# A change to a kernel

A Trainium2 kernel in raw Bass. Each change is traced through the code before it is run; then its result is given, and at the end why.

## The inputs

From the reference program:

~~~python
kernel_name = 'mk_flamingo_gated_d1_seqx_r8_9073a9'
~~~

The reference program's inputs, by name, type and shape:

~~~text
x: float32 [32, 64, 512]
ctx_4096: float32 [32, 64, 512]
g_xattn: float32 [1]
g_ffn: float32 [1]
L0_xattn_Wq: float32 [4096, 512]
L0_xattn_Wk: float32 [1024, 512]
L0_xattn_Wv: float32 [1024, 512]
L0_xattn_Wd: float32 [512, 4096]
L0_ffn_gate_w: float32 [1792, 512]
L0_ffn_gate_su: float32 [1792, 4]
L0_ffn_gate_sv: float32 [4, 512]
L0_ffn_up_w: float32 [1792, 512]
L0_ffn_up_su: float32 [1792, 4]
L0_ffn_up_sv: float32 [4, 512]
L0_ffn_down_w: float32 [512, 1792]
L0_ffn_down_su: float32 [512, 4]
L0_ffn_down_sv: float32 [4, 1792]
~~~

## The kernel

This version passes the check below. Parts that the changes do not touch are left out, as marked.

~~~python
from contextlib import ExitStack
import concourse.bass as bass
from concourse import mybir
F32 = mybir.dt.float32
F32R = mybir.dt.float32r
ALU = mybir.AluOpType
ACT = mybir.ActivationFunctionType
AX = mybir.AxisListType
P = 128
B, S, D = 32, 64, 512
T = B * S
TT = T // P
KC = D // P
HKV, G, DK = 8, 4, 128
C = 256
NCH = T // C
CB = C // S
CT = C // P
NU = HKV * NCH
HS = S // 2
NR = 2 * G
LR = S + HS
I = 1792
NJ = I // P
NP = 3 * NJ
R = 4
NTB = D // HS
SCALE = float(DK) ** -0.5
MASKED = -3.0e38
EPS = 1e-5
NB = 2
BT = T // (2 * NB)
NHP = HKV * G // 2
NV, NK = NCH, HKV // 2
Q0 = NV + NK
NQ = Q0 + NB * NHP
NW = NQ - NV
NF = NB * NJ
def bass_flamingo_gated_block(nc, x, ctx_t, g_xattn, g_ffn, w1, wq, wd, wf, sf_l, sf_r, out):
    with ExitStack() as es:
        flamingo(nc, es, x, ctx_t, g_xattn, g_ffn, w1, wq, wd, wf, sf_l, sf_r, out)
def flamingo(nc, es, x, ctx_t, g_xattn, g_ffn, w1, wq, wd, wf, sf_l, sf_r, out):
    base = 16512
    def at(kib, name, shape, dt=F32):
        return nc.alloc_sbuf_tensor_at(name, shape, dt, offset=base + int(kib * 1024))
    def sem(name):
        return es.enter_context(nc.semaphore(name))
    def f32(ap):
        return ap.bitcast(F32)
    def f32r(ap):
        return ap.bitcast(F32R)
    kd = nc.dram_tensor("k_scratch", [HKV, NCH, P, C], F32).ap()
    vd = nc.dram_tensor("v_scratch", [HKV, NCH, P, CT, DK], F32).ap()
    qd = nc.dram_tensor("q_scratch", [HKV, NCH, P, 2, CB, 2, S], F32).ap()
    ed = nc.dram_tensor("ffn_eff_scratch", [NP, P, D], F32).ap()
    td = nc.dram_tensor("x2_scratch", [TT // 2, 2, NTB, HS, NTB // 4, HS], F32).ap()
# ... lines 57 to 109 left out
    X = at(23, "X", [P, TT, D])
# ... lines 111 to 139 left out
    banks = es.enter_context(nc.psum_tensor("bank", [P, 8, 512], F32))
# ... lines 141 to 186 left out
    LOADS = [0, 1, 2, 3, *range(1, NCH)]
    E_GAP = (NV - 1, NV)
    E_AT = {q: m for m, q in enumerate(q for q in range(NQ) if q not in E_GAP)}
    E_MOVE = E_AT[NV + 1]
    STATS = {q: m for m, q in enumerate((0, 3, 5, 7, 11, 15, 19, 23))}
    APPLY, COLUMNS, X_SPLIT = ({q + n: m for q, m in STATS.items()} for n in range(1, 4))
    WD_FIRST = range(NQ - 8, NQ - 4)
    WV_ORDER = (0, 4, 3, 2, 1, 5, 6)
    def c_load(j):
        return j + 3 if j else 0
    def c_buffer(i):
        return c_raw[i % 2] if i else c_first
    def by_block(ap):
        return ap.rearrange("p k (b h s) -> p k h b s", h=2, s=HS)
    def rows_of(ap):
        return ap.rearrange("p k (b s) -> p k b s", s=HS)
    V_BUFFER = (0, 1, 0, 1, 0, 0, 0, 0)
    def v_stored(q):
        return V_BUFFER[:q].count(V_BUFFER[q])
    def wq_pair(w):
        n = (w - NK) % NHP
        return n // 2, n % 2
    def w_buffer(w):
        return w if w < 2 else 2 + w % 2
    def block_of(q):
        return (q - Q0) // NHP
    def result(q, e, half):
        if q < NV:
            return v_st[V_BUFFER[q]][:, 4 * e:4 * e + 4, half, :]
        if q < Q0:
            return kq[q % 2][:, e, :, half * P:(half + 1) * P]
        return q_st[q % 2][:, :, 2 * half:2 * half + 2, e, :]
    def split(q, ap):
        if q < Q0:
            return ap.rearrange("p (n c) -> p n c", n=4)
        return ap.rearrange("p (n c s) -> p n c s", n=4, c=2)
    NWD = NU // 4
    def second(u):
        return u % (NU // 2) // 4, 4 * (u // (NU // 2)) + u % 4
    def o_buffer(u):
        return 2 if u == 1 else u % 2
    def last_unit(m):
        return NU // 2 * (m // 4) + NU // 2 - 4 + m % 4
    NPAIR = NU // 2
    def output_bank(i):
        if i >= 2 * NU - 4:
            return 4 + i - (2 * NU - 4)
        if i == 2 * NU - 5:
            return 2
        if i < 2:
            return 1 - i
        return 6 if i % 4 == 1 else (3 * (i // 4) + i % 4 + (i % 4 == 0)) % 2 ^ 1
    def output_before(i):
        n = 3 * (i // 4) + (0, 0, 1, 2)[i % 4] - 2
        return 4 * (n // 3) + (0, 2, 3)[n % 3]
    def score_bank(u):
        return 5 if u in (1, 3) else u - 2 if u in (4, 5) else 6 + u % 2
    def prob_of(p):
        return prob[p % 2 if p >= 2 else 2 + p]
    def pt_of(p):
        return pt[p % 2 if p >= 2 else 2 + p]
    def key_block(u, half, b):
        at = b * S + half * HS if second(u)[1] < NCH // 2 else half * P + b * HS
        return k_sb[u % 2][:, at:at + HS]
    def value_bank(u):
        return 4 if u < 2 or u >= NU - 2 else 2
    def value_columns(u):
        return slice(u % 2 * G * S, (u % 2 + 1) * G * S)
    WD_LATE = {2 * k: (k, (0, 1)) for k in range(2, NWD)}
    WD_EARLY = {2 * k + 1: (k, (0, 1, 2, 3) if k == 1 else (2, 3)) for k in range(1, NWD)}
# ... lines 257 to 260 left out
    F_FIRST = NPAIR - 2
    def d_buffer(n):
        return 0 if n % 2 == 0 else 1 if n < 13 else 2
    def down_bank(n, k):
        return 4 + k % 4 if n < NF - 1 else (0, 1, 3, 4, 2, 5, 6, 7)[k]
    def ffn_tile(n, k):
        return 2 * (4 * (n // NJ) + k % 4) + k // 4
    block = es.enter_context(nc.Block())
    @block.sync
    def _(sp):
        def load_c(i):
            if 3 <= i < 6:
                sp.wait_ge(a_chi, i - 1)
                sp.wait_ge(c_split, i - 2)
            if i >= 6:
                sp.wait_ge(g_cl, 3 * (i - 4))
            sp.dma_start(c_buffer(i)[:, :, :], ctx_t[LOADS[i]]).then_inc(d_c[i % 2], 16)
        def store_k(c):
            for n in range(4):
                sp.wait_ge(a_k, 4 * c + n + 1)
                sp.dma_start(kd[:, c].rearrange("h p t -> p h t")[:, 2 * n:2 * n + 2, :],
                             k_st[:, 2 * n:2 * n + 2, :]).then_inc(d_ko[n], 16)
        def load_w1(part):
            i, j = W1_PARTS[part]
            to = wk_raw[:, i:j, :] if i < HKV else wv_raw[:, i - HKV:j - HKV, :]
            sp.dma_start(to, w1[i:j].rearrange("n p d -> p n d")).then_inc(d_w1[part], 16)
        def load_x(m):
            if m:
                sp.wait_ge(p_xt, 2 * m)
            sp.dma_start(x_st[:, :, :], x[2 * m:2 * m + 2].rearrange("n p d -> p n d")).then_inc(d_x, 16)
        def load_w(w):
            if w < 2:
                sp.wait_ge(v_wvl, 7)
                sp.wait_ge(d_vo[1], 16 * 2)
            elif w < 4:
                sp.wait_ge(p_p[3], NV)
            else:
                sp.wait_ge(g_wa, 3 * (w - 1))
            if w < NK:
                raw = w1[2 * w:2 * w + 2].rearrange("e p d -> p e d")
            else:
                g, ep = wq_pair(w)
                raw = wq[g][:, ep * 2 * D:(ep + 1) * 2 * D].rearrange("p (e d) -> p e d", e=2)
            sp.dma_start(w_raw[w_buffer(w)][:, :, :], raw).then_inc(d_wq[w % 2], 16)
        def load_lr(m):
            if m:
                sp.wait_ge(v_lr, 2 * m)
            if m == E_MOVE:
                sp.wait_ge(v_e, m)
            sp.dma_start(el_raw[m >= E_MOVE][:, :], sf_l[m]).then_inc(d_lr, 16)
            sp.dma_start(er_raw[m >= E_MOVE][:, :], sf_r[m]).then_inc(d_lr, 16)
        def load_e(m):
            if m:
                sp.wait_ge(v_e, m)
            if m == E_MOVE:
                sp.wait_ge(p_p[3], NV)
            sp.dma_start(e_raw[m >= E_MOVE][:, :], wf[m]).then_inc(d_e, 16)
        def store_e(m):
            sp.wait_ge(v_e, m + 1)
            sp.dma_start(ed[m], e_eff[:, :]).then_inc(d_eo, 16)
        def store_q(q):
            sp.wait_ge(a_c11, q + 1)
            sp.wait_ge(v_c22, q + 1)
            sp.wait_ge(v_c21, q + 1)
            sp.wait_ge(v_c12, q + 1)
            if q < NV:
                sp.dma_start(vd[:, q].rearrange("h p t d -> p h (t d)"),
                             v_st[V_BUFFER[q]][:, :, :, :].rearrange("p h t d -> p h (t d)")).then_inc(d_vo[V_BUFFER[q]], 16)
                return
            w = q - NV
            if w < NK:
                for e in range(2):
                    sp.dma_start(kd[2 * w + e, NCH // 2:].rearrange("a p t -> p a t"),
                                 kq[q % 2][:, e, :, :]).then_inc(d_kq[w % 2], 16)
                return
            b, (g, ep) = block_of(q), wq_pair(w)
            sp.dma_start(qd[g, 4 * b:4 * b + 4, :, ep].rearrange("a p c e s -> p a (c e s)"),
                         q_st[q % 2][:, :, :, :, :].rearrange("p a c e s -> p a (c e s)")).then_inc(d_qo[w % 2], 16)
        def load_wd(k):
            if k:
                sp.wait_ge(g_wd, 4 * k)
            sp.dma_start(wd_raw[:, :, :], wd[k % HKV].rearrange("p (e d) -> p e d", e=G)).then_inc(d_wd, 16)
        def load_X(n):
            sp.dma_start(X[:, 4 * n:4 * n + 4, :], x[4 * n:4 * n + 4].rearrange("n p d -> p n d")).then_inc(d_X, 16)
        def load_q_k(u):
            g, c = second(u)
            last = (c // 4) * NHP + 2 * g + 1
            if u >= 2:
                sp.wait_ge(p_st, u - 1)
            for n in (last - 1, last):
                sp.wait_ge(d_qo[n % 2], 16 * (n // 2 + 1))
            sp.dma_start(q_sb[u % 2][:, :, :, :, :].rearrange("p a c e s -> p (a c e s)"),
                         qd[g, c].rearrange("p a c e s -> p (a c e s)")).then_inc(d_q[u % 2], 16)
            sp.dma_start(k_sb[u % 2][:, :], kd[g, c]).then_inc(d_k[u % 2], 16)
        def load_v(u):
            g, c = second(u)
            if u >= 2:
                sp.wait_ge(p_o, u - 1)
            sp.dma_start(v_sb[u % 2][:, :, :], vd[g, c]).then_inc(d_v[u % 2], 16)
        sp.dma_start(c_first[:, :2, :], ctx_t[0][:, :2, :]).then_inc(d_c0, 16)
        load_w1(0)
        sp.dma_start(c_first[:, 2:, :], ctx_t[0][:, 2:, :]).then_inc(d_c1, 16)
        for part in range(1, 5):
            load_w1(part)
        load_c(1)
        for part in range(5, len(W1_PARTS)):
            load_w1(part)
        load_c(2)
        sp.dma_start(graw[:, 0:1], g_xattn[None, :].to_broadcast([P, 1])).then_inc(d_g, 16)
        sp.dma_start(graw[:, 1:2], g_ffn[None, :].to_broadcast([P, 1])).then_inc(d_g, 16)
        load_c(3)
        store_k(0)
        load_x(0)
        load_lr(0)
        load_e(0)
        load_c(4)
        store_k(1)
        load_c(5)
        store_k(2)
        store_k(3)
        def quad_dmas(q):
            w = q - NV
            m = E_AT[q] if q in E_AT else 0
            if q:
                store_q(q - 1)
            if m:
                store_e(m - 1)
                load_e(m)
            if q + 6 < len(LOADS):
                load_c(q + 6)
            if q in E_AT and m + 1 < NP:
                load_lr(m + 1)
            if q in (NV - 4, NV - 3):
                load_w(q - NV + 4)
            if w == 0:
                load_w(2)
            if 0 <= w and w + 3 < NW:
                load_w(w + 3)
            if q in COLUMNS and COLUMNS[q] < 7:
                load_x(COLUMNS[q] + 1)
        for q in range(NQ):
            if q == NQ - 2:
                load_q_k(2)
                load_q_k(3)
            quad_dmas(q)
            if q == NQ - 3:
                load_wd(1)
            if q == NQ - 1:
                load_q_k(4)
                load_q_k(5)
                store_q(q)
                store_e(NP - 1)
                load_v(2)
                load_v(3)
                load_q_k(6)
                load_q_k(7)
            if q == Q0 + NHP:
                sp.wait_ge(p_p[3], Q0 + NHP)
                load_wd(0)
            if q in range(Q0 + NHP + 1, Q0 + NHP + 3):
                load_X(q - Q0 - NHP - 1)
            if q == Q0 + NHP + 8:
                sp.wait_ge(v_xlo, 8)
                for n in range(4):
                    sp.wait_ge(d_ko[n], 16 * NCH // 2)
                sp.wait_ge(d_vo[0], 16 * V_BUFFER.count(0))
                sp.wait_ge(d_vo[1], 16 * V_BUFFER.count(1))
                for n in range(2):
                    sp.wait_ge(d_kq[n], 16 * NK)
                for u in range(2):
                    load_q_k(u)
                    load_v(u)
        def turn_columns(m):
            t = xt2[m >= 4]
            sp.wait_ge(v_xt2, m + 1)
            for a in range(4):
                sp.dma_start(td[m, :, :, :, a, :].rearrange("p b i j -> i (p b) j"),
                             t[a * HS:(a + 1) * HS, :, :].rearrange("i p (b j) -> i (p b) j", j=HS)).then_inc(d_xt2, 16)
            sp.wait_ge(d_xt2, 64 * (m + 1))
            if m:
                sp.wait_ge(v_x2lo, m if m <= 4 else 2 * m - 4)
            for n, (p, half) in enumerate(((1, 0), (0, 0), (0, 1), (1, 1))):
                sp.dma_start(xb2[:, n, :, :],
                             td[m, p, 8 * half:8 * half + 8].rearrange("(k b) i a j -> (b i) k (a j)", b=4)).then_inc(d_xb2, 16)
        def load_f(n):
            j = n % NJ
            if n:
                sp.wait_ge(g_fw, 3 * n)
            sp.dma_start(f_raw[:, :, :], ed[3 * j:3 * j + 2].rearrange("n p d -> p n d")).then_inc(d_f, 16)
        def load_down(n):
            if n:
                sp.wait_ge(g_dn, n)
            sp.dma_start(dn_raw[:, :], ed[3 * (n % NJ) + 2]).then_inc(d_dn, 16)
        for p in range(3, NPAIR):
# ... lines 455 to 459 left out
            if p == 4:
# ... lines 461 to 463 left out
                load_X(3)
            if p % 2 == 1 and p // 2 + 1 < NWD:
                load_wd(p // 2 + 1)
            if p == NPAIR - 4:
                sp.wait_ge(d_eo, 16 * NP)
                for n in range(2):
                    sp.wait_ge(d_qo[n], 16 * NB * NHP // 2)
# ... lines 471 to 493 left out
    def _(pe):
        def three_pass(to, pairs, start=True, stop=True, onto=False):
            n = 0
            for (ah, al), (bh, bl) in pairs:
                for a, b in ((ah, bh), (ah, bl), (al, bh)):
                    last = pe.matmul(to, a, b, start=(start and n == 0), stop=(stop and n == 3 * len(pairs) - 1),
                                     skip_group_check=onto)
                    n += 1
            return last
        def keys(c):
# ... lines 504 to 507 left out
            for h in range(HKV):
                to = bank[h // 2][:, (h % 2) * C:(h % 2 + 1) * C]
                if c == 0:
                    pe.wait_ge(v_wk, h + 1)
                if h % 2 == 0 and c:
                    pe.wait_ge(a_k, 4 * c + h // 2 - 3)
                pairs = [((wk_hi[:, h, k, :], wk_lo[:, h, k, :]), (c_hi[p][:, k, :], c_lo[p][:, k, :]))
                         for k in range(KC)]
                if c == 0 and h == 0:
                    pe.wait_ge(v_c0, 1)
                    three_pass(to, pairs[:2], stop=False)
# ... lines 519 to 524 left out
        def columns(m):
            for p in range(2):
                pe.wait_ge(a_xn, 2 * m + p + 1)
                if m:
                    pe.wait_ge(a_xt, 2 * m + p - 1)
                for k in range(KC):
                    last = pe.transpose(f32r(bank[4 + p][:, k * P:(k + 1) * P]), x_cols[:, p, k * P:(k + 1) * P],
                                        ident_r[:, :])
                last.then_inc(p_xt, 1)
        def effective(m):
            pe.wait_ge(v_lr, 2 * (m + 1))
            pe.wait_ge(a_lr, 2 * (m + 1))
            if m:
                pe.wait_ge(v_e, m)
            pe.matmul(bank[7][:, :], el[:96, :], er[:96, :], start=True, stop=True).then_inc(p_e, 1)
# ... lines 540 to 542 left out
        def product(q, n, to, a, b, onto=False):
            w, s = q - NV, q % 4
            if q < NV:
                pairs = [((cc[:, s, 0, b, k, :], cc[:, s, 1, b, k, :]), (wv_hi[:, a, k, :], wv_lo[:, a, k, :]))
                         for k in range(2)]
                out = bank[to][:, :]
            else:
                right = cc if q < Q0 else xc[block_of(q)]
                pairs = [((wa_hi[w % 2][:, a, k, :], wa_lo[w % 2][:, a, k, :]),
                          (right[:, :, 0, b, k, :], right[:, :, 1, b, k, :])) for k in range(2)]
                out = bank[to][:, :].rearrange("p (s t) -> p s t", s=4)
            three_pass(out, pairs, start=not onto, onto=onto).then_inc(p_p[n], 1)
        def quad(q):
            if q == 0:
                pe.wait_ge(v_wvl, 7)
                pe.wait_ge(a_k, 4 * NCH // 2 - 3)
            else:
                pe.wait_ge(a_c11, q)
            if q < NV:
                pe.wait_ge(a_ch, 3 * (q + 1))
                pe.wait_ge(g_cl, 3 * (q + 1))
            else:
                pe.wait_ge(a_wa, 3 * (q - NV + 1))
                pe.wait_ge(g_wa, 3 * (q - NV + 1))
            if q >= Q0:
                pe.wait_ge(a_xhi, 4 * (block_of(q) + 1))
                pe.wait_ge(v_xlo, 4 * (block_of(q) + 1))
            product(q, 1, 0, 0, 0)
            if q:
                pe.wait_ge(v_t2, q)
            else:
                pe.wait_ge(a_k, 4 * NCH // 2 - 2)
            product(q, 6, 1, 4, 4)
            if q:
                pe.wait_ge(v_c12, q)
            else:
                pe.wait_ge(a_k, 4 * NCH // 2 - 1)
            product(q, 5, 2, 3, 3)
            if q in COLUMNS:
                columns(COLUMNS[q])
            if q:
                pe.wait_ge(v_c21, q)
            else:
                pe.wait_ge(a_k, 4 * NCH // 2)
            product(q, 4, 3, 2, 6)
            pe.wait_ge(a_s1, q + 1)
            product(q, 2, 0, 1, 1, onto=True)
            pe.wait_ge(v_t1, q + 1)
            product(q, 7, 1, 5, 5, onto=True)
            if q in E_AT:
                effective(E_AT[q])
            pe.wait_ge(a_s5, q + 1)
            product(q, 3, 2, 6, 2, onto=True)
        def scores(u):
# ... lines 597 to 608 left out
            if u >= 8:
                pe.wait_ge(v_turn, u - 1)
            if u >= 8 and u % 2 == 0:
                pe.wait_ge(v_y, 2 * u - 10)
            columns = bank[score_bank(u)][:, :G * LR].rearrange("p (a e s) -> p a e s", a=2, e=2)
# ... lines 614 to 620 left out
        def weighted_values(u):
            pe.wait_ge(v_pt, u // 2 + 1)
            pe.wait_ge(d_v[u % 2], 16 * (u // 2 + 1))
            if u == 0:
                pe.wait_ge(v_turn, 4)
                pe.wait_ge(v_e, NP)
            elif u == 2:
                pe.wait_ge(v_turn, 6)
            if u and u % 2 == 0:
                pe.wait_ge(v_o, 2 * u)
            if u == NU - 2:
# ... lines 632 to 634 left out
            for half in range(2):
                for b in range(CB):
                    rows = slice(b * HS, (b + 1) * HS)
                    to = bank[value_bank(u) + b][:, value_columns(u)].rearrange("p (e s) -> p e s", e=G)
                    last = pe.matmul(to[:, :, half * HS:], v_sb[u % 2][rows, half, :],
                                     turned[rows, :, S:] if half else turned[rows, :, :S],
                                     start=not half, stop=bool(half), skip_group_check=True)
            last.then_inc(p_o, 1)
        def output(i):
# ... lines 644 to 654 left out
            elif i < 4:
                pe.wait_ge(v_y, i - 1)
            elif i < 2 * NU - 5 and i % 4 == 1:
                pe.wait_ge(v_turn, min((i + 7) // 2, NU - 2) + 1)
            elif i < 2 * NU - 5:
# ... lines 660 to 695 left out
        def ffn_product(n, number, to, a, b, onto=False):
            blk = n // NJ
            lo = x2_lo_last[:, :, 0] if blk == 1 and b == 6 else x2_lo[blk][:, :, b]
            three_pass(bank[to][:, :].rearrange("p (s t) -> p s t", s=4),
                       [((wf_hi[:, a, k, :], wf_lo[:, a, k, :]), (x2_hi[blk][:, :, b, k, :], lo[:, :, k, :]))
                        for k in range(2)], start=not onto, onto=onto).then_inc(p_f[number], 1)
        def gate_up(n):
            if n % NJ == 0:
# ... lines 704 to 766 left out
    def _(a):
        def chi(c):
            a.wait_ge(d_c[c % 2], 16 * ((c + 1) // 2))
            if c >= 2:
                a.wait_ge(p_k, 4 * (c - 1))
            a.activation(c_hi[c % 2][:, :, :], c_buffer(c)[:, :, :], ACT.Copy).then_inc(a_chi, 1)
        def wv_hi_of(n):
            k = WV_ORDER[n]
            if k < 3:
                part = {0: 0, 1: 2, 2: 6}[k]
                a.wait_ge(d_w1[5 + part // 2], 16)
                raw = wv_raw[:, part:part + 2, :]
            else:
                a.wait_ge(v_ws, 4)
                raw = wvs[:, k - 3, :, :]
            a.activation(wv_hi[:, k, :, :], raw, ACT.Copy).then_inc(a_wvh, 1)
        def keys_out(c):
            for n in range(4):
                a.wait_ge(p_k, 4 * c + n + 1)
                if c:
                    a.wait_ge(d_ko[n], 16 * c)
                a.activation(k_st[:, 2 * n:2 * n + 2, :], bank[n][:, :].rearrange("p (h t) -> p h t", h=2),
                             ACT.Copy).then_inc(a_k, 1)
                if 1 <= c <= 2 and 4 * (c - 1) + n < 7:
                    wv_hi_of(4 * (c - 1) + n)
        def c_combinations(j):
            s, raw = j % 4, by_block(c_buffer(c_load(j))[:, :, :])
            if j == 0:
                a.wait_ge(d_c0, 16)
                a.wait_ge(d_c1, 16)
            else:
                a.wait_ge(d_c[c_load(j) % 2], 16 * ((c_load(j) + 1) // 2))
            a.wait_ge(g_ct, 4 * (j + 1))
            if 1 <= j <= 3:
                a.wait_ge(p_k, 4 * NCH // 2)
                if j == 3:
                    for n in range(4):
                        a.wait_ge(d_ko[n], 16 * NCH // 2)
            if j >= 4:
                a.wait_ge(p_p[3], j - 3)
            a.activation(rows_of(cc[:, s, 0, 0:2, :, :].rearrange("p n k t -> p (n k) t")), raw[:, :, 0],
                         ACT.Copy).then_inc(a_ch, 1)
            a.activation(rows_of(cc[:, s, 0, 2, :, :]), raw[:, 2:, 1], ACT.Copy).then_inc(a_ch, 1)
            a.activation(cc[:, s, 0, 3:7, :, :], ct[:, :, :, :], ACT.Copy).then_inc(a_ch, 1)
        def apply1(m):
            a.wait_ge(g_nm, m + 1)
            for p in range(2):
                a.activation(x_st[:, p, :], x_st[:, p, :], ACT.Identity, bias=shift[:, p:p + 1],
                             scale=rstd[:, p:p + 1]).then_inc(a_xn, 1)
        def x_columns(m):
            a.wait_ge(p_xt, 2 * m + 1)
            if m:
                a.wait_ge(v_xlo, m)
            a.activation(xb[:, 1:3, :, :], bank[4][:, :].rearrange("p (n k t) -> p n k t", n=2, k=2),
                         ACT.Copy).then_inc(a_xt, 1)
            a.wait_ge(p_xt, 2 * m + 2)
            a.activation(xb[:, 0:4:3, :, :], bank[5][:, :].rearrange("p (n k t) -> p n k t", n=2, k=2),
                         ACT.Copy).then_inc(a_xt, 1)
        def x_hi(m):
            a.wait_ge(g_t, 4 * (m + 1))
            if m < 2:
                a.wait_ge(v_wvl, 7)
                a.wait_ge(p_k, 4 * NCH // 2)
                a.wait_ge(g_cl, 3)
            else:
                a.wait_ge(p_p[3], NV if m < 4 else Q0)
            a.activation(xc[m // 4][:, m % 4, 0, :, :, :], xb[:, 1:8, :, :], ACT.Copy).then_inc(a_xhi, 1)
        def left_hi(w):
            p, raw, sums = w % 2, w_raw[w_buffer(w)], ws[w_buffer(w)]
            a.wait_ge(d_wq[p], 16 * (w // 2 + 1))
            if w == 0:
                a.wait_ge(g_cl, 3 * NCH)
            elif w == 1:
                a.wait_ge(p_p[3], NV)
            else:
                a.wait_ge(p_p[3], NV + w - 1)
            a.activation(wa_hi[p][:, 0:2, :, :].rearrange("p n k d -> p (n k d)"), raw[:, 0, :],
                         ACT.Copy).then_inc(a_wa, 1)
            a.activation(wa_hi[p][:, 2, :, :].rearrange("p k d -> p (k d)"), raw[:, 1, D // 2:],
                         ACT.Copy).then_inc(a_wa, 1)
            a.wait_ge(g_s, 4 * (w + 1))
            a.activation(wa_hi[p][:, 3:7, :, :], sums[:, :, :, :], ACT.Copy).then_inc(a_wa, 1)
        def lr_hi(m):
            a.wait_ge(d_lr, 32 * (m + 1))
            if m:
                a.wait_ge(p_e, m)
            a.activation(el[:, :], el_raw[m >= E_MOVE][:, :], ACT.Copy).then_inc(a_lr, 1)
            a.activation(er[:, :], er_raw[m >= E_MOVE][:, :], ACT.Copy).then_inc(a_lr, 1)
        def quad(q):
            w = q - NV
            if -1 <= w < NW - 1 and q < NQ - 1:
                left_hi(w + 1)
            a.wait_ge(p_p[1], q + 1)
            if q:
                a.wait_ge(v_t2, q)
            a.activation(s1[:, :], bank[0][:, :], ACT.Copy).then_inc(a_s1, 1)
            if q == 0:
                lr_hi(0)
            a.wait_ge(p_p[5], q + 1)
            if q:
                a.wait_ge(v_c22, q)
            a.activation(s5[:, :], bank[2][:, :], ACT.Copy).then_inc(a_s5, 1)
            if q in X_SPLIT:
                x_hi(X_SPLIT[q])
            if q in COLUMNS:
                x_columns(COLUMNS[q])
            a.wait_ge(p_p[2], q + 1)
            if 2 <= q < NV:
                a.wait_ge(d_vo[V_BUFFER[q]], 16 * v_stored(q))
            if q == NV:
                a.wait_ge(d_vo[0], 16 * V_BUFFER.count(0))
            if 2 <= w < NK + 2:
                a.wait_ge(d_kq[w % 2], 32 * (w // 2))
            if w >= NK + 2:
                a.wait_ge(d_qo[w % 2], 16 * ((w - NK) // 2))
            a.activation(result(q, 0, 0), split(q, bank[0][:, :]), ACT.Copy).then_inc(a_c11, 1)
            if q + 2 < NCH:
                c_combinations(q + 2)
            if q + 1 in E_AT:
                lr_hi(E_AT[q + 1])
            if q in APPLY:
                apply1(APPLY[q])
            if q == NQ - 2:
                exponentials(0)
        def output_hi(k, e):
            if e == 0:
                a.wait_ge(d_wd, 16 * (k + 1))
                if k >= 2:
                    a.wait_ge(p_y, 8 * (k - 1))
                if k == 1:
                    a.wait_ge(p_p[3], NQ)
                    a.wait_ge(v_e, NP)
            a.activation(wd_hi[k % 2][:, e, :], wd_raw[:, e, :], ACT.Copy).then_inc(a_wd, 1)
        def exponentials(p):
            a.wait_ge(g_sub, 2 * p + 2)
            a.activation(prob_of(p)[:, :, :], prob_of(p)[:, :, :], ACT.Exp, scale=SCALE).then_inc(a_exp, 1)
        def out_hi(u):
            a.wait_ge(p_o, u // 2 * 2 + 2)
            if u % 2:
                a.wait_ge(v_o, 2 * u)
            if u >= 2:
                a.wait_ge(p_y, 2 * u - 2)
            for n in range(2):
                a.activation(o_hi[u % 2][:, :, n * P:(n + 1) * P].rearrange("p e (b s) -> p b e s", b=2),
                             banks[:, value_bank(u) + 2 * n:value_bank(u) + 2 * n + 2, value_columns(u)].rearrange(
                                 "p b (e s) -> p b e s", e=G), ACT.Copy).then_inc(a_o, 1)
        def apply2(m):
            a.wait_ge(g_nm, 8 + m + 1)
            if m:
                a.wait_ge(v_xt2, m)
            for p in range(2):
                a.activation(xn2[:, p, :], X[:, 2 * m + p, :], ACT.Identity, bias=shift[:, p:p + 1],
                             scale=rstd[:, p:p + 1]).then_inc(a_xn2, 1)
        def x2_hi_of(m):
            blk, s = m // 4, m % 4
            if m < 4:
                a.wait_ge(g_t2, 4 * (m + 1))
            else:
                a.wait_ge(v_x2s, 4 * (m - 3))
            if m == 4:
                a.wait_ge(p_y, 2 * NU)
            if m == 7:
                a.wait_ge(p_yf, 8 * 12)
            a.activation(x2_hi[blk][:, s].rearrange("p n k t -> p (n k) t"),
                         xb2[:, 1:8, :, :].rearrange("p n k t -> p (n k) t"), ACT.Copy).then_inc(a_x2hi, 1)
        def gate_up_hi(n, part):
            if part == 0:
                a.wait_ge(d_f, 16 * (n + 1))
                if n:
                    a.wait_ge(p_f[2], n)
                a.activation(wf_hi[:, 0:2, :, :].rearrange("p n k d -> p (n k d)"), f_raw[:, 0, :],
                             ACT.Copy).then_inc(a_fw, 1)
            if part == 1:
                if n:
                    a.wait_ge(p_f[4], n)
                a.activation(wf_hi[:, 2, :, :].rearrange("p k d -> p (k d)"), f_raw[:, 1, D // 2:],
# ... lines 943 to 948 left out
        def down_hi(n):
            a.wait_ge(d_dn, 16 * (n + 1))
            if 0 < n < NF - 1:
                a.wait_ge(p_yf, 8 * n)
            a.activation(dn_hi[n == NF - 1][:, :], dn_raw[:, :], ACT.Copy).then_inc(a_dn, 1)
        def d_hi_of(n, half):
            a.wait_ge(v_m, 2 * n + half + 1)
            if n >= 2:
                a.wait_ge(p_yf, 8 * (n - 1))
            if n == 13:
                a.wait_ge(v_x2lo, 12)
            a.activation(d_hi[d_buffer(n)][:, half, :], bank[2 * half][:, :], ACT.Copy).then_inc(a_d, 1)
        def scaled(k):
            n = NF - 2
            a.wait_ge(p_yf, 8 * n + k + 1)
            if k == 5:
                a.wait_ge(v_m, 2 * NF - 1)
            elif k == 6:
                a.wait_ge(v_f12, NF)
            else:
                a.wait_ge(g_c22, NF)
                a.wait_ge(v_f21, NF)
            a.activation((f1, ft1, ft2)[k - 5][:, :], bank[down_bank(n, k)][:, :], ACT.Copy,
                         scale=tg[:, 1:2]).then_inc(a_yf, 1)
# ... lines 973 to 1057 left out
    def _(v):
        def c0_lo(half):
            part = slice(2 * half, 2 * half + 2)
            v.wait_ge(a_chi if half else a_c0, 1)
            v.tensor_tensor(c_lo[0][:, part, :], c_first[:, part, :], f32(c_hi[0][:, part, :]),
                            ALU.subtract).then_inc(v_c1 if half else v_c0, 1)
        def wv_sums():
            for part in range(5, 9):
                v.wait_ge(d_w1[part], 16)
            v.wait_ge(a_w1, HKV)
            v.wait_ge(v_wk, HKV)
            a11, a12, a21, a22 = (wv_raw[:, 2 * n:2 * n + 2, :] for n in range(4))
            v.tensor_tensor(wvs[:, 0], a21, a22, ALU.add).then_inc(v_ws, 1)
            v.tensor_tensor(wvs[:, 2], a11, a21, ALU.subtract).then_inc(v_ws, 1)
            v.wait_ge(v_ws, 1)
            v.tensor_tensor(wvs[:, 1], wvs[:, 0], a11, ALU.subtract).then_inc(v_ws, 1)
            v.wait_ge(v_ws, 3)
            v.tensor_tensor(wvs[:, 3], a12, wvs[:, 1], ALU.subtract).then_inc(v_ws, 1)
        def wv_lo_of(n):
            k = WV_ORDER[n]
            raw = wv_raw[:, {0: 0, 1: 2, 2: 6}[k]:{0: 2, 1: 4, 2: 8}[k], :] if k < 3 else wvs[:, k - 3, :, :]
            v.wait_ge(a_wvh, n + 1)
            v.wait_ge(v_ws, 4)
            v.tensor_tensor(wv_lo[:, k, :, :], raw, f32(wv_hi[:, k, :, :]), ALU.subtract).then_inc(v_wvl, 1)
        def ln_bn(rows):
            for p in range(2):
                v.bn_stats(bn[:, p, :], rows(p)).then_inc(v_bn, 1)
        def ln_moments(n):
            v.wait_ge(v_bn, 2 * n + 2)
            if 1 <= n <= 12:
                v.wait_ge(g_nm, n)
            for p in range(2):
                v.bn_aggr(moments[:, p, :], bn[:, p, :]).then_inc(v_ln, 1)
            v.wait_ge(v_ln, 2 * n + 2)
            v.tensor_scalar(veps[:, :], moments[:, :, 1], EPS, None, ALU.add).then_inc(v_eps, 1)
            if n < 12:
                v.tensor_scalar(neg_mean[:, :], moments[:, :, 0], -1.0, None, ALU.mult).then_inc(v_nm, 1)
        def stats1(m):
            v.wait_ge(d_x, 16 * (m + 1))
            ln_bn(lambda p: x_st[:, p, :])
        def x_lo(m):
            v.wait_ge(a_xhi, m + 1)
            to = xc[m // 4][:, m % 4]
            v.tensor_tensor(to[:, 1], xb[:, 1:8, :, :], f32(to[:, 0]), ALU.subtract).then_inc(v_xlo, 1)
        def lr_lo(m):
            v.wait_ge(a_lr, 2 * (m + 1))
            n = m >= E_MOVE
            for to, raw, part in ((el, el_raw[n], slice(64, 96)), (er, er_raw[n], slice(32, 64))):
                v.tensor_tensor(to[part, :], raw[part, :], f32(to[part, :]), ALU.subtract).then_inc(v_lr, 1)
        def effective(m):
            v.wait_ge(p_e, m + 1)
            v.wait_ge(d_e, 16 * (m + 1))
            if m:
                v.wait_ge(d_eo, 16 * m)
            v.tensor_tensor(e_eff[:, :], bank[7][:, :], e_raw[m >= E_MOVE][:, :], ALU.mult).then_inc(v_e, 1)
        def quad(q):
            w = q - NV
            if q:
                v.wait_ge(v_c12, q)
            v.wait_ge(p_p[6], q + 1)
            v.wait_ge(a_s1, q + 1)
            v.tensor_tensor(t1[:, :], bank[1][:, :], s1[:, :], ALU.add).then_inc(v_t1, 1)
            if q == 0:
                lr_lo(0)
            if q in APPLY:
                if q - 1 not in X_SPLIT:
                    stats1(APPLY[q])
                ln_moments(APPLY[q])
            if q - 1 in X_SPLIT:
                x_lo(X_SPLIT[q - 1])
            if q == NQ - 2:
                maxima(0)
            if q == NQ - 1:
                inverse(0)
                maxima(1)
                probs_turned(0)
            v.wait_ge(p_p[7], q + 1)
            if q:
                v.wait_ge(v_c21, q)
            v.tensor_tensor(t2[:, :], bank[1][:, :], s1[:, :], ALU.add).then_inc(v_t2, 1)
            if q >= NQ - 2:
                effective(E_AT[q])
            v.wait_ge(v_t2, q + 1)
            v.wait_ge(a_s5, q + 1)
            if 2 <= q < NV:
                v.wait_ge(d_vo[V_BUFFER[q]], 16 * v_stored(q))
            if q == NV:
                v.wait_ge(d_vo[0], 16 * V_BUFFER.count(0))
            if 2 <= w < NK + 2:
                v.wait_ge(d_kq[w % 2], 32 * (w // 2))
            if w >= NK + 2:
                v.wait_ge(d_qo[w % 2], 16 * ((w - NK) // 2))
            v.tensor_tensor(result(q, 1, 1), split(q, t2[:, :]), split(q, s5[:, :]), ALU.add).then_inc(v_c22, 1)
            v.wait_ge(p_p[4], q + 1)
            v.tensor_tensor(result(q, 1, 0), split(q, t2[:, :]), split(q, bank[3][:, :]),
                            ALU.subtract).then_inc(v_c21, 1)
            v.wait_ge(p_p[3], q + 1)
            v.tensor_tensor(result(q, 0, 1), split(q, bank[2][:, :]), split(q, t1[:, :]), ALU.add).then_inc(v_c12, 1)
            if q in E_AT and q < NQ - 2:
                effective(E_AT[q])
            if q + 1 in E_AT:
                lr_lo(E_AT[q + 1])
            if q in STATS and q in X_SPLIT:
                stats1(STATS[q])
            if q == NQ - 2:
                sums(0)
        def turned(u):
            v.wait_ge(p_st, u + 1)
            v.transpose(prob_of(u // 2)[:, u % 2 * G:(u % 2 + 1) * G, :].rearrange("p n k -> p (n k)"),
                        bank[score_bank(u)][:, :G * LR]).then_inc(v_turn, 1)
        def maxima(p):
            v.wait_ge(g_mask, p + 1)
            if p:
                v.wait_ge(g_sub, 2 * p)
            for n, keys in enumerate((slice(0, HS), slice(HS, LR))):
                v.tensor_reduce(row_max[:, :, n], prob_of(p)[:, :, keys], AX.X, ALU.max).then_inc(v_max, 1)
        def sums(p):
            v.wait_ge(a_exp, p + 1)
            for n, keys in enumerate((slice(0, HS), slice(HS, LR))):
                v.tensor_reduce(row_sum[:, :, n], prob_of(p)[:, :, keys], AX.X, ALU.add).then_inc(v_sum, 1)
        def inverse(p):
            v.wait_ge(v_sum, 2 * p + 2)
            if p:
                v.wait_ge(g_p, 2 * p)
            v.reciprocal(row_inv[:, :, :], row_sum[:, :, :]).then_inc(v_inv, 1)
        def probs_turned(p):
            v.wait_ge(g_p, 2 * p + 2)
            if p == 2:
                v.wait_ge(g_wa, 3 * NW)
            if p >= 4:
                v.wait_ge(p_o, 2 * p - 2)
            v.transpose(pt_of(p)[:, :, :].rearrange("p n k -> p (n k)"),
                        prob_of(p)[:, :, :].rearrange("p n k -> p (n k)")).then_inc(v_pt, 1)
        def out_lo(u):
            if u >= 2:
                v.wait_ge(p_y, 2 * u - 2)
            if u == 3:
                v.wait_ge(d_eo, 16 * NP)
            for n in range(2):
                v.wait_ge(a_o, 2 * u + n + 1)
                lo, hi = (o[:, :, n * P:(n + 1) * P].rearrange("p e (b s) -> p b e s", b=2)
                          for o in (o_lo[o_buffer(u)], o_hi[u % 2]))
                v.tensor_tensor(lo, banks[:, value_bank(u) + 2 * n:value_bank(u) + 2 * n + 2, value_columns(u)].rearrange(
                    "p b (e s) -> p b e s", e=G), f32(hi), ALU.subtract).then_inc(v_o, 1)
        def add_to_x(i):
            u, t = i // 2, i % 2
            v.wait_ge(p_y, i + 1)
            if i == 0:
                v.wait_ge(d_X, 32)
            if i == NU:
                v.wait_ge(d_X, 64)
            to = X[:, CT * second(u)[1] + t, :]
            v.scalar_tensor_tensor(to, bank[output_bank(i)][:, :], tg[:, 0:1], to, ALU.mult, ALU.add).then_inc(v_y, 1)
        def stats2(m):
            v.wait_ge(v_y, 2 * last_unit(m) + 2)
            if m:
                if m <= 4:
                    v.wait_ge(a_xn2, 2 * m)
                else:
                    v.wait_ge(g_xn, 2 * (m - 4))
            ln_bn(lambda p: X[:, 2 * m + p, :])
        def turned2(m):
            if m < 4:
                v.wait_ge(a_xn2, 2 * m + 2)
            else:
                v.wait_ge(g_xn, 2 * (m - 4) + 2)
            if m:
                v.wait_ge(d_xt2, 64 * m)
            v.transpose(xt2[m >= 4][:, :, :].rearrange("p n d -> p (n d)"),
                        xn2[:, :, :].rearrange("p n d -> p (n d)")).then_inc(v_xt2, 1)
        def x2_sums(m):
            n = 4 * (m - 4)
            v.wait_ge(d_xb2, 64 * (m + 1))
            v.tensor_tensor(xb2[:, 4], xb2[:, 0], xb2[:, 1], ALU.subtract).then_inc(v_x2s, 1)
            v.tensor_tensor(xb2[:, 6], xb2[:, 3], xb2[:, 0], ALU.subtract).then_inc(v_x2s, 1)
            v.wait_ge(v_x2s, n + 1)
            v.tensor_tensor(xb2[:, 5], xb2[:, 3], xb2[:, 4], ALU.subtract).then_inc(v_x2s, 1)
            v.wait_ge(v_x2s, n + 3)
            v.tensor_tensor(xb2[:, 7], xb2[:, 5], xb2[:, 2], ALU.subtract).then_inc(v_x2s, 1)
        def x2_lo_of(m, last=False):
            blk, s = m // 4, m % 4
            v.wait_ge(a_x2hi, m + 1)
            for to, part in ([(x2_lo[0], slice(0, 7))] if blk == 0 else
                             [(x2_lo_last, slice(6, 7))] if last else [(x2_lo[1], slice(0, 6))]):
                v.tensor_tensor(to[:, s].rearrange("p n k t -> p (n k) t"),
                                xb2[:, 1 + part.start:1 + part.stop, :, :].rearrange("p n k t -> p (n k) t"),
                                f32(x2_hi[blk][:, s, part]).rearrange("p n k t -> p (n k) t"),
                                ALU.subtract).then_inc(v_x2lo, 1)
        def ffn_sums(n):
            v.wait_ge(p_f[6], n + 1)
            v.wait_ge(a_f1, n + 1)
            if n:
                v.wait_ge(v_f12, n)
            v.tensor_tensor(ft1[:, :], bank[1][:, :], f1[:, :], ALU.add).then_inc(v_f1, 1)
# ... lines 1252 to 1265 left out
        def d_lo_of(n, half):
            v.wait_ge(a_d, 2 * n + half + 1)
            if n >= 2:
                v.wait_ge(p_yf, 8 * (n - 1))
            v.tensor_tensor(d_lo[d_buffer(n)][:, half, :], bank[2 * half][:, :], f32(d_hi[d_buffer(n)][:, half, :]),
                            ALU.subtract).then_inc(v_d, 1)
        def gated_second(n):
            v.wait_ge(a_silu, 2 * n + 2)
            v.wait_ge(g_c22, n + 1)
            v.tensor_tensor(bank[2][:, :], bank[2][:, :], f5[:, :], ALU.mult).then_inc(v_m, 1)
        def add_ffn(n, tiles):
            for k in tiles:
                v.wait_ge(p_yf, 8 * n + k + 1)
                if n == NF - 1 and k >= 5:
                    v.wait_ge(g_yf, k - 4)
                to = X[:, ffn_tile(n, k), :]
                v.scalar_tensor_tensor(to, bank[down_bank(n, k)][:, :], tg[:, 1:2], to, ALU.mult, ALU.add).then_inc(v_yf, 1)
# ... lines 1283 to 1349 left out
        for n in range(NF):
# ... lines 1351 to 1376 left out
            if n in SUMS2:
                x2_lo_of(SUMS2[n])
            if n in ROWS2 and n not in SUMS2:
                stats2(ROWS2[n])
        add_ffn(NF - 1, range(8))
    @block.gpsimd
    def _(g):
# ... lines 1384 to 1391 left out
        def c_lo_of(c):
            g.wait_ge(a_chi, c + 1)
            if c >= 2:
                g.wait_ge(p_k, 4 * (c - 1))
            g.tensor_tensor(c_lo[c % 2][:, :, :], c_buffer(c)[:, :, :], f32(c_hi[c % 2][:, :, :]),
                            ALU.subtract).then_inc(c_split, 1)
# ... lines 1398 to 1413 left out
        def c_combinations_lo(j):
            to, raw = cc[:, j % 4], by_block(c_buffer(c_load(j))[:, :, :])
            g.wait_ge(a_ch, 3 * j + 1)
            g.tensor_tensor(rows_of(to[:, 1, 0:2].rearrange("p n k t -> p (n k) t")), raw[:, :, 0],
                            rows_of(f32(to[:, 0, 0:2]).rearrange("p n k t -> p (n k) t")),
                            ALU.subtract).then_inc(g_cl, 1)
            g.wait_ge(a_ch, 3 * j + 2)
            g.tensor_tensor(rows_of(to[:, 1, 2]), raw[:, 2:, 1], rows_of(f32(to[:, 0, 2])),
                            ALU.subtract).then_inc(g_cl, 1)
            g.wait_ge(a_ch, 3 * j + 3)
            g.tensor_tensor(to[:, 1, 3:7], ct[:, :, :, :], f32(to[:, 0, 3:7]), ALU.subtract).then_inc(g_cl, 1)
        def ln_pow(n):
            g.wait_ge(v_eps, n + 1)
            if 1 <= n <= 8:
                g.wait_ge(a_xn, 2 * n)
            elif 8 < n <= 12:
                g.wait_ge(a_xn2, 2 * (n - 8))
            g.tensor_tensor(rstd[:, :], veps[:, :], neg_half[:, :], ALU.pow).then_inc(g_pow, 1)
            if n < 12:
                g.wait_ge(g_pow, n + 1)
                g.wait_ge(v_nm, n + 1)
                g.tensor_tensor(shift[:, :], neg_mean[:, :], rstd[:, :], ALU.mult).then_inc(g_nm, 1)
        def x_sums(m):
            g.wait_ge(a_xt, 2 * m + 2)
            g.tensor_tensor(xb[:, 4], xb[:, 0], xb[:, 1], ALU.subtract).then_inc(g_t, 1)
            g.tensor_tensor(xb[:, 6], xb[:, 3], xb[:, 0], ALU.subtract).then_inc(g_t, 1)
            g.wait_ge(g_t, 4 * m + 1)
            g.tensor_tensor(xb[:, 5], xb[:, 3], xb[:, 4], ALU.subtract).then_inc(g_t, 1)
            g.wait_ge(g_t, 4 * m + 3)
            g.tensor_tensor(xb[:, 7], xb[:, 5], xb[:, 2], ALU.subtract).then_inc(g_t, 1)
        def left_sums(w):
# ... lines 1445 to 1448 left out
            if w == 1:
                g.wait_ge(v_lr, 2 * E_MOVE)
            if w == 2:
                g.wait_ge(p_p[3], NV)
# ... lines 1453 to 1461 left out
        def left_lo(w):
            p, raw, sums = w % 2, w_raw[w_buffer(w)], ws[w_buffer(w)]
            raws = (raw[:, 0, :], raw[:, 1, D // 2:], sums[:, :, :, :].rearrange("p n k d -> p (n k d)"))
            for n, (part, raw) in enumerate(zip((slice(0, 2), slice(2, 3), slice(3, 7)), raws)):
                g.wait_ge(a_wa, 3 * w + n + 1)
                g.tensor_tensor(wa_lo[p][:, part, :, :].rearrange("p n k d -> p (n k d)"), raw,
                                f32(wa_hi[p][:, part, :, :]).rearrange("p n k d -> p (n k d)"),
                                ALU.subtract).then_inc(g_wa, 1)
        def output_lo(h, e):
            g.wait_ge(a_wd, 4 * h + e + 1)
            g.tensor_tensor(wd_lo[h % 2][:, e, :], wd_raw[:, e, :], f32(wd_hi[h % 2][:, e, :]),
                            ALU.subtract).then_inc(g_wd, 1)
        def masked(p):
            if p == 0:
                g.wait_ge(v_const, 4)
            g.wait_ge(v_turn, 2 * p + 2)
            to = prob_of(p)[:, :, :].rearrange("p n (j k) -> p n j k", j=3)[:, :, 0:3:2, :]
            g.tensor_tensor(to, to, mask[:, :].rearrange("p (o j k) -> p o j k", o=1, j=1).broadcast_to([P, NR, 2, HS]),
                            ALU.add).then_inc(g_mask, 1)
        def less_max(p):
            g.wait_ge(v_max, 2 * p + 2)
            for n, keys in enumerate((slice(0, HS), slice(HS, LR))):
                to = prob_of(p)[:, :, keys]
                g.tensor_tensor(to, to, row_max[:, :, n:n + 1].broadcast_to([P, NR, keys.stop - keys.start]),
                                ALU.subtract).then_inc(g_sub, 1)
        def over_sum(p):
            g.wait_ge(v_inv, p + 1)
            for n, keys in enumerate((slice(0, HS), slice(HS, LR))):
                to = prob_of(p)[:, :, keys]
                g.tensor_tensor(to, to, row_inv[:, :, n:n + 1].broadcast_to([P, NR, keys.stop - keys.start]),
                                ALU.mult).then_inc(g_p, 1)
        def apply2(m):
            g.wait_ge(g_pow, 8 + m + 1)
            if m:
                g.wait_ge(v_xt2, m)
            for p in range(2):
                g.tensor_scalar(xn2[:, p, :], X[:, 2 * m + p, :], moments[:, p, 0:1], rstd[:, p:p + 1], ALU.subtract,
                                ALU.mult).then_inc(g_xn, 1)
        def x2_sums(m):
            g.wait_ge(d_xb2, 64 * (m + 1))
            g.tensor_tensor(xb2[:, 4], xb2[:, 0], xb2[:, 1], ALU.subtract).then_inc(g_t2, 1)
            g.tensor_tensor(xb2[:, 6], xb2[:, 3], xb2[:, 0], ALU.subtract).then_inc(g_t2, 1)
            g.wait_ge(g_t2, 4 * m + 1)
            g.tensor_tensor(xb2[:, 5], xb2[:, 3], xb2[:, 4], ALU.subtract).then_inc(g_t2, 1)
            g.wait_ge(g_t2, 4 * m + 3)
            g.tensor_tensor(xb2[:, 7], xb2[:, 5], xb2[:, 2], ALU.subtract).then_inc(g_t2, 1)
# ... lines 1508 to 1521 left out
        def ffn_left_lo(n, part):
            g.wait_ge(a_fw, 3 * n + part + 1)
            cols, raw = ((slice(0, 2), f_raw[:, 0, :]), (slice(2, 3), f_raw[:, 1, D // 2:]),
                         (slice(3, 7), fs[:, :, :, :].rearrange("p n k d -> p (n k d)")))[part]
            g.tensor_tensor(wf_lo[:, cols, :, :].rearrange("p n k d -> p (n k d)"), raw,
                            f32(wf_hi[:, cols, :, :]).rearrange("p n k d -> p (n k d)"),
                            ALU.subtract).then_inc(g_fw, 1)
        def down_lo(n):
            g.wait_ge(a_dn, n + 1)
            g.tensor_tensor(dn_lo[n == NF - 1][:, :], dn_raw[:, :], f32(dn_hi[n == NF - 1][:, :]),
                            ALU.subtract).then_inc(g_dn, 1)
        def second_up(n):
            g.wait_ge(v_f2, n + 1)
            g.wait_ge(a_f5, n + 1)
            g.tensor_tensor(f5[:, :], ft2[:, :], f5[:, :], ALU.add).then_inc(g_c22, 1)
# ... lines 1537 to 1554 left out
        def add_scaled(k):
            to = X[:, ffn_tile(NF - 2, k), :]
            g.wait_ge(a_yf, k - 4)
            g.tensor_tensor(to, to, (f1, ft1, ft2)[k - 5][:, :], ALU.add).then_inc(g_yf, 1)
# ... lines 1559 to 1565 left out
        for q in range(NQ):
# ... lines 1567 to 1570 left out
            if q + 2 < NCH:
                c_sums(q + 2)
            if q < NV and q in APPLY:
                ln_pow(APPLY[q])
            if q + 2 < NCH:
                c_combinations_lo(q + 2)
            if 0 <= w + 1 < NW:
                left_lo(w + 1)
            if q == NV and q in APPLY:
                ln_pow(APPLY[q])
            if 0 <= w + 2 < NW:
                left_sums(w + 2)
            if q > NV and q in APPLY:
                ln_pow(APPLY[q])
            if q in COLUMNS:
                x_sums(COLUMNS[q])
            if q in WD_FIRST:
                output_lo(0, q - WD_FIRST[0])
# ... lines 1589 to 1623 left out
def kernel(**inputs):
# ... lines 1625 to 1635 left out
    down = a["L0_ffn_down_w"].T.reshape(NJ, P, D)
    wf = np.stack([*up, down], 1).reshape(NP, P, D)
    su, sv = ({n: a[f"L0_ffn_{n}_{x}"] for n in ("gate", "up", "down")} for x in ("su", "sv"))
    left, right = np.zeros((NJ, 3, 4, 32, P), np.float32), np.zeros((NJ, 3, 4, 32, KC, P), np.float32)
# ... lines 1640 to 1647 left out
    arrays = {
        "x": a["x"].reshape(TT, P, D), "ctx_t": ctx, "g_xattn": a["g_xattn"], "g_ffn": a["g_ffn"],
        "w1": np.concatenate([wk, wv]), "wq": wq, "wd": wd, "wf": wf,
        "sf_l": left.reshape(NP, P, P), "sf_r": right.reshape(NP, P, D),
    }
    arrays = {k: np.ascontiguousarray(v) for k, v in arrays.items()}
    nc = bacc.Bacc("TRN2", target_bir_lowering=False, num_devices=1)
    args = [nc.dram_tensor(f"in_{k}", v.shape, F32, kind="ExternalInput").ap() for k, v in arrays.items()]
    out = nc.dram_tensor("out", [TT, P, D], F32, kind="ExternalOutput").ap()
# ... lines 1657 to 1660 left out
~~~

## The check

Each version is built for the chip and then run in the instruction-level simulator with its race detector on. The run must end, and the outputs must be finite and agree with the reference within bounds. A version can fail by a data race, a semaphore race, a deadlock, NaN or inf, wrong values, a read of memory that it has not written, or a refusal by the build. The simulator fills memory that was never written with NaN and refuses most reads of bytes that still belong to an earlier tile.

## Change 1, to the kernel above

~~~diff
--- before.py
+++ after.py
@@ -383,13 +383,13 @@
             m = E_AT[q] if q in E_AT else 0
             if q:
                 store_q(q - 1)
+            if q in E_AT and m + 1 < NP:
+                load_lr(m + 1)
             if m:
                 store_e(m - 1)
                 load_e(m)
             if q + 6 < len(LOADS):
                 load_c(q + 6)
-            if q in E_AT and m + 1 < NP:
-                load_lr(m + 1)
             if q in (NV - 4, NV - 3):
                 load_w(q - NV + 4)
             if w == 0:
@@ -854,12 +854,16 @@
             a.activation(er[:, :], er_raw[m >= E_MOVE][:, :], ACT.Copy).then_inc(a_lr, 1)
         def quad(q):
             w = q - NV
-            if -1 <= w < NW - 1 and q < NQ - 1:
+            copy_first = q in COLUMNS and w >= 0
+            copied_first = copy_first and q - 1 in X_SPLIT
+            if -1 <= w < NW - 1 and q < NQ - 1 and not copy_first:
                 left_hi(w + 1)
             a.wait_ge(p_p[1], q + 1)
             if q:
                 a.wait_ge(v_t2, q)
             a.activation(s1[:, :], bank[0][:, :], ACT.Copy).then_inc(a_s1, 1)
+            if copy_first:
+                left_hi(w + 1)
             if q == 0:
                 lr_hi(0)
             a.wait_ge(p_p[5], q + 1)
@@ -868,7 +872,7 @@
             a.activation(s5[:, :], bank[2][:, :], ACT.Copy).then_inc(a_s5, 1)
             if q in X_SPLIT:
                 x_hi(X_SPLIT[q])
-            if q in COLUMNS:
+            if q in COLUMNS and not copied_first:
                 x_columns(COLUMNS[q])
             a.wait_ge(p_p[2], q + 1)
             if 2 <= q < NV:
@@ -880,6 +884,8 @@
             if w >= NK + 2:
                 a.wait_ge(d_qo[w % 2], 16 * ((w - NK) // 2))
             a.activation(result(q, 0, 0), split(q, bank[0][:, :]), ACT.Copy).then_inc(a_c11, 1)
+            if copied_first:
+                x_columns(COLUMNS[q])
             if q + 2 < NCH:
                 c_combinations(q + 2)
             if q + 1 in E_AT:
@@ -1120,8 +1126,7 @@
             if q == 0:
                 lr_lo(0)
             if q in APPLY:
-                if q - 1 not in X_SPLIT:
-                    stats1(APPLY[q])
+                stats1(APPLY[q])
                 ln_moments(APPLY[q])
             if q - 1 in X_SPLIT:
                 x_lo(X_SPLIT[q - 1])
@@ -1157,8 +1162,6 @@
                 effective(E_AT[q])
             if q + 1 in E_AT:
                 lr_lo(E_AT[q + 1])
-            if q in STATS and q in X_SPLIT:
-                stats1(STATS[q])
             if q == NQ - 2:
                 sums(0)
         def turned(u):
~~~

### Trace

Step 1. The diff, hunk by hunk.
- Sync queue, `quad_dmas`: `load_lr(m + 1)` moves ahead of `store_e(m - 1)`, `load_e(m)` and `load_c(q + 6)`. It touches `el_raw`, `er_raw`, `d_lr`, and the waits on `v_lr` and `v_e`.
- Scalar `quad`, top: for `q in COLUMNS and w >= 0`, `left_hi(w + 1)` moves behind the copy of `bank[0]` into `s1`. It touches `wa_hi`, `a_wa`, `a_s1`.
- Scalar `quad`, middle and end: where `copied_first` holds, `x_columns` moves behind the `a_c11` copy. It touches banks 4 and 5, `xb`, `a_xt`.
- Vector `quad`: `stats1(APPLY[q])` now always runs in the APPLY quad, and the early `stats1(STATS[q])` at the quad's end is removed. It touches `x_st`, `bn`, `v_bn`.

Step 2. The constants. NCH = 2048/256 = 8, so NV = 8, NK = 4, Q0 = 12, NHP = 16, NQ = 12 + 32 = 44, NW = 36, NP = 42. `E_GAP = (NV - 1, NV)` is (7, 8). `E_AT` maps 0..6 to 0..6, then 9 to 7, and 43 to 41. `E_MOVE = E_AT[NV + 1]` = E_AT[9] = 7. STATS has keys 0, 3, 5, 7, 11, 15, 19, 23; APPLY 1, 4, 6, 8, 12, 16, 20, 24; COLUMNS 2, 5, 7, 9, 13, 17, 21, 25; X_SPLIT 3, 6, 8, 10, 14, 18, 22, 26.

Step 3. The moved load, first trips. Does `load_lr(m + 1)` now wait for something that a later item of the same sync queue must supply? At q = 0, m = 0: `load_lr(1)` waits `v_lr` >= 2, given by `lr_lo(0)` in vector quad 0, after t1. That needs `load_lr(0)`, issued in the prologue. At q = 1, m = 1: `load_lr(2)` waits `v_lr` >= 4, from `lr_lo(1)` at the end of vector quad 0. It stands behind `effective(0)`, which needs `d_e` >= 16, from `load_e(0)` of the prologue. Both trips go through.

Step 4. A middle trip, q = 5, m = 5: `load_lr(6)` waits `v_lr` >= 12, from `lr_lo(5)` at the end of vector quad 4, behind `effective(4)`. That one needs `d_e` >= 80, from `load_e(0)` to `load_e(4)`; the last of them was issued in `quad_dmas(4)`. It also needs `d_eo` >= 64, from `store_e(3)`, issued in `quad_dmas(4)` too. Nothing behind the wait is needed.

Step 5. The trip q = 6, m = 6. `load_lr(7)` first waits `v_lr` >= 14, from `lr_lo(6)` at the end of vector quad 5, behind `effective(5)`; `load_e(5)` was issued in `quad_dmas(5)`, so this clears. Next comes `if m == E_MOVE: sp.wait_ge(v_e, m)` with m = 7: `v_e` must reach 7.

`v_e` rises by one in `effective(m)` of the vector queue. Seven increments mean that `effective(6)` has finished. That instruction is preceded by `v.wait_ge(d_e, 16 * (m + 1))`, that is `d_e` >= 112: seven loads of `e_raw`. The loads issued before this point are `load_e(0)` in the prologue and `load_e(1)` to `load_e(5)` in `quad_dmas(1)` to `quad_dmas(5)`, six in all, so `d_e` stands at 96. The seventh, `load_e(6)`, is the `load_e(m)` of this same `quad_dmas(6)`, and the new order places it below `load_lr(m + 1)`.

Step 6. Can another queue supply either count? The printed code increments `d_e` only in `load_e`, and `load_e` belongs to the sync block; its only calls are the prologue's `load_e(0)` and the one in `quad_dmas`. The waits on the total, such as `pe.wait_ge(v_e, NP)` and `sp.wait_ge(d_eo, 16 * NP)`, agree with one increment of `v_e` per m, and `effective` runs in order on the vector queue. The sync queue handles its waits and DMA issues in program order, so nothing below a blocked wait is issued. The circle is closed: sync waits for `effective(6)`, which waits for `load_e(6)`, which sits behind sync's wait. In the old order `load_e(6)` came first, waiting only `v_e` >= 6, so the `v_e` >= 7 wait could be met.

Step 7. How far do the other queues get? Vector stops in quad 6 at `effective(6)`, after its c12 result. PE needs vector's later increments in quad 7, for example `v_t2` = 8, and stops soon after. Sync holds back `load_c` from q = 6 and `store_e(5)` as well. Every engine runs dry, and no data hazard is needed for this.

Step 8. Scalar moves, briefly. `copy_first` holds at q = 9, 13, 17, 21, 25. `copied_first` asks that q - 1 be in X_SPLIT: 8 is, while 12, 16, 20 and 24 are not, so only q = 9 changes. There `left_hi(2)` follows s1; its wait `p_p[3]` >= 9 is met by quad 8, and PE quad 9 needs `a_wa` >= 6, given by `left_hi(1)` in scalar quad 8. PE wants `a_wa` for w = 2 only in quad 10. No ring here.

Step 9. At q = 9, `x_columns(3)` behind `a_c11` waits `p_xt` >= 7 and 8 and `v_xlo` >= 3. PE runs `columns(3)` before its product 4, ahead of the product 2 that gates `a_c11`. `x_lo(2)` runs in vector quad 9 between t1 and t2 and waits `a_xhi` >= 3, from scalar quad 8. The next reader, `x_sums(3)`, waits `a_xt` >= 8. The order is kept.

Step 10. Vector statistics. Only q = 3 was in both STATS and X_SPLIT, so `stats1(1)` moves from the end of quad 3 to quad 4. It waits `d_x` >= 32, from `load_x(1)` in `quad_dmas(2)`, which waits `p_xt` >= 2 from PE quad 2. `ln_moments(1)` still waits `v_bn` >= 4, and the calls keep the order 0, 1, 2. The earlier reads of `bn` ended before, since `ln_moments(0)` waits `v_ln` >= 2. Nothing is lost with the removed block.

Step 11. Weighing. The scalar and vector moves hold up where printed; `left_sums` is partly left out and does not bear on this. The reordered sync queue blocks itself at q = 6 on every schedule, because the wait `v_e` >= 7 needs a load that the same queue issues afterwards. The forecast is a deadlock, with sync in `load_lr(7)` and vector in `effective(6)`.

Verdict before the run: it deadlocks (chance of passing: 2 in 100).

### Result

The version deadlocked.

~~~text
DeadlockException: Deadlock detected!
simulate(): machine quiescent with 38 timeline(s) still parked — deadlock:
  core 0 I-10627: parked on SemWait { wait: SyncWait { sync_type: semaphore, id: 219, ant_name: Some("v_xlo"), wait_mode: sem_ge_imm, wait_value: Some(2), wait_reg: None }, receive_overhead_ns: 8 }
  core 0 I-12840: parked on SemWait { wait: SyncWait { sync_type: semaphore, id: 130, ant_name: Some("d_e"), wait_mode: sem_ge_imm, wait_value: Some(112), wait_reg: None }, receive_overhead_ns: 11 }
  core 0 I-16252: parked on SemWait { wait: SyncWait { sync_type: semaphore, id: 195, ant_name: Some("a_xt"), wait_mode: sem_ge_imm, wait_value: Some(6), wait_reg: None }, receive_overhead_ns: 35 }
[cut]
~~~

## Trying a fix

Step 5 found this: the parked `d_e` >= 112 is vector's wait in `effective(6)`; `v_xlo` >= 2 fits scalar's `x_columns(2)`. The rest, but for the printed `a_xt` >= 6, is cut. A repair must issue `load_e(m)` before `load_lr(m + 1)`, while leaving the latter ahead of `load_c(q + 6)`.

~~~diff
--- before.py
+++ after.py
@@ -384,9 +384,9 @@
             if q:
                 store_q(q - 1)
-            if q in E_AT and m + 1 < NP:
-                load_lr(m + 1)
             if m:
                 store_e(m - 1)
                 load_e(m)
+            if q in E_AT and m + 1 < NP:
+                load_lr(m + 1)
             if q + 6 < len(LOADS):
                 load_c(q + 6)
~~~

At q = 6 `load_e(6)` is now issued first, so `effective(6)` can raise `v_e` to 7 and release `load_lr(7)`. `load_lr` still precedes `load_c` for q = 0 to 4, where its `v_lr` wait needs only context loads issued earlier. No wait or count changes. The remaining risk is a fault in the scalar or vector moves that the deadlock hid, or in a left-out line; the printed waits for those moves hold. Chance of passing: 90 in 100.

The patched version passed the check.

The run confirms that issuing `store_e(m - 1)` and `load_e(m)` first removes the cycle; the patched version was not run on a chip. A repair needs both, not `load_e(m)` alone: `effective(6)` also waits `d_eo` >= 96, and the sixth store, `store_e(5)`, stood behind the blocked `load_lr(7)` too. The patch adds no wait; it restores the old order of these calls for every m, though only `load_lr(7)` had to follow them. The part of the change that set `load_lr` ahead of `store_e` and `load_e` is given up; it still precedes `load_c` for q = 0 to 4. No scalar or vector hunk ran alone.

## Why change 1 failed

The deciding rule comes from the code: one queue's program order behind a semaphore wait. In the passing kernel the `E_MOVE` wait stood below `load_e(m)`, which protected it. A chip would hang too (not run); the Trainium skill's page on debugging hangs lists unsatisfiable semaphore waits as a cause.

The trace in hindsight. Steps 5 and 6 decided it, but they named only `load_e(6)` and missed `store_e(5)`, which `effective(6)` needs as well. Step 7 is false in one clause, "Sync holds back `load_c` from q = 6": `LOADS` has 11 entries, and 6 + 6 = 12 is not below 11, so no `load_c` is due there; the last, `load_c(10)`, is at q = 4. `store_e(5)` is indeed held back. PE itself stops in quad 7 at `v_t1` >= 8; `v_t2` = 8 is asked for only in its quad 8. Step 8's "only q = 9 changes" holds for `x_columns` alone: under `copy_first`, `left_hi` also moves behind `s1` at q = 13, 17, 21 and 25, which the step did not trace. Step 6 rested on printed calls, while parts of the sync block are left out; the parked `d_e` wait agrees with it, while sync's own parked wait is not among the printed lines. The patched version keeps the scalar and vector moves of steps 8 to 10, and the check found no fault in them together.

To carry over. When an instruction with its waits is moved up an in-order queue, evaluate each wait, a conditional one at its special index (here `m == E_MOVE`), and check that nothing now issued behind it on that queue is needed, directly or through another queue, to meet it.
